# A change to a kernel

A Trainium2 kernel in raw Bass for eight cores. Each change is traced through the code before it is run; then its result is given, and at the end why.

## The inputs

From the reference program:

~~~python
kernel_name = 'mk_conv_attn_hybrid_d2_conv_nchw256_r2_8dfcd2'
~~~

The reference program's inputs, by name, type and shape, before any split over the cores:

~~~text
x: float32 [16, 128, 32, 32]
L0_conv_key_v_input_reduction: float32 [16, 128, 32, 32]
L0_conv_Wq: float32 [256, 128]
L0_conv_gq: float32 [256]
L0_conv_bq: float32 [256]
L0_conv_mq: float32 [256]
L0_conv_vq: float32 [256]
L0_conv_Wkv: float32 [32, 128]
L0_conv_gkv: float32 [32]
L0_conv_bkv: float32 [32]
L0_conv_mkv: float32 [32]
L0_conv_vkv: float32 [32]
L0_conv_Wp: float32 [128, 256]
L0_conv_gp: float32 [128]
L0_conv_bp: float32 [128]
L0_conv_mp: float32 [128]
L0_conv_vp: float32 [128]
L1_attn_ln_a_g: float32 [4, 128]
L1_attn_ln_a_b: float32 [4, 128]
L1_attn_Wq: float32 [4, 128, 256]
L1_attn_Wk: float32 [4, 128, 256]
L1_attn_Wv: float32 [4, 128, 256]
L1_attn_Wg: float32 [4, 128, 24]
L1_attn_Wo: float32 [4, 256, 128]
L1_attn_ln_f_g: float32 [2, 128]
L1_attn_ln_f_b: float32 [2, 128]
L1_attn_W1: float32 [2, 128, 256]
L1_attn_b1: float32 [2, 256]
L1_attn_W2: float32 [2, 256, 128]
L1_attn_b2: float32 [2, 128]
L1_ffn_router_w: float32 [8, 128]
L1_ffn_w1: float32 [8, 128, 128]
L1_ffn_b1: float32 [8, 128]
L1_ffn_w2: float32 [8, 128, 128]
L1_ffn_b2: float32 [8, 128]
~~~

## The kernel

This version passes the check below. Parts that the changes do not touch are left out, as marked.

~~~python
from contextlib import ExitStack
import concourse.bass as bass
import concourse.mybir as mybir
import numpy as np
F32 = mybir.dt.float32
BF16 = mybir.dt.bfloat16
F32R = mybir.dt.float32r
U32 = mybir.dt.uint32
ALU = mybir.AluOpType
ACT = mybir.ActivationFunctionType
AX = mybir.AxisListType
P = 128
CORES = 8
BATCH, C, TOK = 16, 128, 1024
IMAGES = BATCH // CORES
H, DH = 8, 32
HD = H * DH
R = 4
NBLK = TOK // R
G = NBLK // P
T = G * R
HC = P // DH
CH = H // HC
LAYERS, FFNS = 4, 2
# ... lines 25 to 40 left out
FCOLS = FB2 + C
# ... lines 42 to 52 left out
def build(nc, x, constants, tri, iota8, nsa_w, ffn_w, conv_wq, conv_wp, conv_wkv, conv_bn,
          moe_w1, moe_w2, moe_rw, moe_b1, moe_b2, x1_store, out):
    ctx = ExitStack()
    with ctx:
# ... lines 57 to 63 left out
        ps = ctx.enter_context(nc.psum_tensor("ps", [P, 8, BANK], F32))
# ... lines 65 to 92 left out
        hn_head = sb("hn_head", [P, R, C])
# ... lines 94 to 109 left out
        vc = sb("vc", [P, G * HD])
        v_sel = sb("v_sel", [P, VSLOTS, BANK])
        x1s = [v_sel[:, 2 * b:2 * b + 2, :].rearrange("p s (t c) -> p (s t) c", c=C) for b in range(IMAGES)]
        xa = sb("xa", [P, IMAGES * T, C])
        stats = sb("stats", [P, IMAGES * T, 6])
        mv = sb("mv", [P, IMAGES * T, 2])
        veps = sb("veps", [P, IMAGES * T])
        rstd = sb("rstd", [P, IMAGES * T])
        hn = sb("hn", [P, T, C])
# ... lines 119 to 126 left out
        rstd_ready = sem("rstd_ready")
        normed = sem("normed")
        head_normed = sem("head_normed")
# ... lines 130 to 132 left out
        def moments(dve, src, tiles, slots, before):
            for t, m in zip(tiles, slots):
                nc.vector.bn_stats(stats[:, m, :], src[:, t, :]).then_inc(stats_ready, 1)
            for k, m in enumerate(slots):
                dve.wait_ge(stats_ready, before + k + 1)
                nc.vector.bn_aggr(mv[:, m, :], stats[:, m, :]).then_inc(moments_ready, 1)
# ... lines 139 to 155 left out
        with nc.Block() as block:
            @block.sync
            def _(sp):
                for dst, src in ((const[:], constants[:, 0:2 * P]), (mask_in, constants[:, C_MASK:C_MASK + HC * P]),
                                 (bn[:], conv_bn), (cwq_in, conv_wq.rearrange("(a p) c -> p a c", p=P)), (cwp_in, conv_wp),
                                 (cwkv_in, conv_wkv), (tri_in, tri), (iota[:], iota8), (xin, x[0])):
                    sp.dma_start(dst, src).then_inc(weights_in, 16)
                for dst, src in ((xins[1], x[1]), (w[:], nsa_w[:, 0:2, :]), (f_all[:], ffn_w), (mrw[:], moe_rw), (mb1[:], moe_b1), (mb2[:], moe_b2)):
                    sp.dma_start(dst, src).then_inc(layer_weights_in, 16)
# ... lines 165 to 199 left out
            def _(dve):
# ... lines 201 to 222 left out
                nc.vector.tensor_scalar(cwp_in, cwp_in, bn_inv[:, 2:3], None, ALU.mult).then_inc(folded, 1)
# ... lines 224 to 323 left out
        def conv_stage(b):
            xin, x1 = xins[b], x1s[b]
            with nc.Block() as block:
# ... lines 327 to 331 left out
                def _(dve):
# ... lines 333 to 345 left out
                    nc.vector.scalar_tensor_tensor(gsum[:, 1:2], gmv[:, 0:1], gmv[:, 0:1], gmv[:, 1:2],
                                                   ALU.mult, ALU.add).then_inc(gsum_ready, 1)
# ... lines 348 to 350 left out
                    nc.vector.scalar_tensor_tensor(gvar[:], gmom[:, 1:2], LN_EPS, gvar[:], ALU.add,
                                                   ALU.subtract).then_inc(gvar_ready, 1)
                    dve.wait_ge(grstd_ready, 1)
                    for g in range(G):
                        nc.vector.tensor_scalar(
                            yin[:, g * BANK:(g + 1) * BANK].rearrange("c (r n) -> c r n", r=R),
                            xin[:, g * BANK:(g + 1) * BANK].rearrange("c (n r) -> c r n", r=R),
                            gmom[:, 0:1], grstd[:, 0:1], ALU.subtract, ALU.mult).then_inc(y_ready, 1)
                    dve.wait_ge(kv_ready, 2)
                    nc.vector.tensor_reduce(kmax[:], kv_c[0:DH, :], AX.X, ALU.max, negate=True).then_inc(kmax_ready, 1)
                    for a in range(T // 2):
# ... lines 362 to 365 left out
                        nc.vector.tensor_tensor(
# ... lines 367 to 369 left out
                            ALU.subtract).then_inc(q_less, 1)
                    for a in range(T // 2):
# ... lines 372 to 377 left out
                        if a == T // 2 - 1:
                            dve.wait_ge(q_inverse, a + 1)
                            nc.vector.tensor_tensor(rows, rows, sums.unsqueeze(2).broadcast_to([P, 2 * H, DH]),
                                                    ALU.mult).then_inc(q_soft_last, 1)
# ... lines 382 to 390 left out
                    for g in range(G):
                        dve.wait_ge(rstd_ready, g + 1)
                        for t in HALVES[g]:
                            if b == 0:
                                nc.vector.tensor_scalar(hn[:, t, :], x1[:, t, :], mv[:, t, 0:1], rstd_both[:, 1, t:t + 1],
                                                        ALU.subtract, ALU.mult).then_inc(normed, 1)
                            nc.vector.tensor_scalar(xa[:, T * b + t, :], x1[:, t, :], mv[:, t, 0:1], rstd_both[:, 0, t:t + 1],
                                                    ALU.subtract, ALU.mult).then_inc(normed, 1)
                    dve.wait_ge(normed, (2 if b == 0 else 1) * T)
                @block.gpsimd
                def _(pool):
                    pool.wait_ge(gvar_ready, 1)
                    nc.gpsimd.tensor_tensor(grstd[:], gvar[:], minus_half[:, 0:1], ALU.pow).then_inc(grstd_ready, 1)
                    for a in range(T // 2 - 1):
# ... lines 405 to 407 left out
                        nc.gpsimd.tensor_tensor(rows, rows, qsum[:, two, :].rearrange("p t h -> p (t h)").unsqueeze(2)
                                                .broadcast_to([P, 2 * H, DH]), ALU.mult).then_inc(q_soft, 1)
                    for g in range(G):
# ... lines 411 to 416 left out
                        nc.gpsimd.tensor_tensor(rstd_both[:, :, some], var_both[:, :, some],
                                                minus_half[:].rearrange("p (a t) -> p a t", a=2)[:, :, some], ALU.pow).then_inc(rstd_ready, 1)
                @block.tensor
                def _(pe):
# ... lines 421 to 426 left out
                    for t in range(T):
                        dst = ps[:, 2 + t // 2, (t % 2) * HD:(t % 2 + 1) * HD]
# ... lines 429 to 459 left out
                    for g in range(G):
                        pe.wait_ge(att_ready, CH * (g + 1))
                        for r in range(R):
                            dst = ps[:, 2 + g, r * C:(r + 1) * C]
                            lo = g * BANK + r * P
                            for a in range(CH):
                                nc.tensor.matmul(dst, big_b[:, a, lo:lo + P], cwp[:, a, :], start=(a == 0), stop=False)
                            nc.tensor.matmul(dst, ones_rows[:], cbp[:], start=False, stop=False)
                            last = nc.tensor.matmul(
                                dst, xin[:, g * BANK:(g + 1) * BANK].rearrange("c (n r) -> c r n", r=R)[:, r, :],
# ... lines 470 to 583 left out
        GROUPS = IMAGES * G
# ... lines 585 to 594 left out
        SEGS = LAYERS * IMAGES * G
        PER = R * CH
        UNITS = SEGS * PER
        TILES = SEGS * R
        KBANK, XBANK, XBANKS = 2, 4, 4
# ... lines 600 to 610 left out
        def has_ffn(seg):
            return layer_of(seg) % (LAYERS // FFNS) == LAYERS // FFNS - 1
        def ffn_of(seg):
            return layer_of(seg) // (LAYERS // FFNS)
        FFN_SEGS = [k for k in range(LAYERS * IMAGES * G) if has_ffn(k)]
        def fht_side(seg):
            return (seg + 1) % G if seg + 1 < SEGS else seg % G
        def columns(g):
            return hT[:].rearrange("c (r n) -> c r n", r=R)[:, :, g * P:(g + 1) * P]
# ... lines 620 to 628 stand in the diff
        for k in range(SEGS):
            nxt = PER * (k + 1)
            last = k == SEGS - 1
            places = [(UNITS, LAST_TAIL + n) for n in range(len(TAIL))] if last else [(nxt + n, place) for n, place in TAIL]
            at(places[0], ("ot", k, 0), ("ot", k, 1))
            at(places[1], ("wo", k, 0))
            if has_ffn(k):
# ... lines 636 to 638 left out
                at(places[5], ("ff2", k, 0))
        at((BEFORE, 0), ("ht", 0, 0), ("qt", 0, 0), ("kc", 0, 0))
        at((BEFORE, 1), ("qt", 0, 1))
        at((BEFORE, 2), ("qk", 0, R - 1), ("vg", 0, R - 1), *[("qk", 0, r) for r in range(R - 1)])
        at((BEFORE, 3), *[("vg", 0, r) for r in range(R - 1)], ("vc", 0, 0))
        for k in range(1, SEGS):
            for (n, place), job in HEAD:
# ... lines 646 to 648 left out
        for s in range(UNITS + 1):
            now, parts = s < UNITS, range(unit(s)[1] + 1)
# ... lines 651 to 654 left out
        for n in range(len(TAIL)):
            X_ORDER = X_ORDER + jobs_at(UNITS, LAST_TAIL + n)
        X_USE = {key: n for n, key in enumerate(X_ORDER)}
# ... lines 658 to 660 left out
        X_AFTER = [used_before(n, bank) for n, bank in enumerate(X_BANK)]
        LAST_KV = [max([(name, k, r) for name in ("qk", "vg") for r in range(R)], key=X_USE.get) for k in range(SEGS)]
        def x_bank(key):
            return ps[:, X_BANK[X_USE[key]], :]
        DVE_KEYS = ("wo", "ff2")
        ACT_USE = {key: n for n, key in enumerate([key for key in X_ORDER if key[0] not in DVE_KEYS])}
        def evacuated(eng, key):
            if key[0] in DVE_KEYS:
                eng.wait_ge(xa_ready, UPDATES.index(key) + 1)
            else:
                eng.wait_ge(act_out, ACT_USE[key] + 1)
        def read_out(eng, key):
            evacuated(eng, key)
# ... lines 674 to 684 left out
        CHUNKS_BEFORE = [sum(unit(v)[1] + 1 for v in range(u)) for u in range(UNITS + 1)]
# ... lines 686 to 693 left out
        WEIGHTED = [sum(weight_steps(m) for m in range(n)) for n in range(TILES + 1)]
        def terms_count(tile):
            return R + tile % R + 2 + (tile % R == 0)
        TERMED = [sum(2 + (m % R == 0) for m in range(n)) for n in range(TILES + 1)]
        gathers = ps[:, KBANK:KBANK + 2, :].rearrange("p b (h j k d) -> p (b h) j k d", h=2, j=R, k=2)
        OWN_ORDER = (0, 1, BEFORE, 2, 3)
        OWN_JOBS = []
        for k in range(SEGS):
            g = k % G
            slot = 0
            for r in OWN_ORDER:
                t, n = R * g + max(r, 0), max(r, 0) + 1
                q = q_tok[:, t, :].rearrange("p (h d) -> p h d", h=H).unsqueeze(1).broadcast_to([P, n, H, DH])
                if r == BEFORE:
                    keys, dst = kv_prev[:, g, 0, :].rearrange("p (h d) -> p h d", h=H).unsqueeze(1), lw[:, t, :, 0].unsqueeze(1)
                else:
                    keys, dst = kv[:, g, 0:n, 0, :].rearrange("p j (h d) -> p j h d", h=H), lg[:, t, :, 0:n].rearrange("p h j -> p j h")
                OWN_JOBS.append((r, n, slot, q, keys, dst))
# ... lines 712 to 715 left out
        NORMS = [("head", k) for k in range(G, GROUPS)]
        for k in range(SEGS):
            if has_ffn(k):
                NORMS.append(("ffn", k))
            if k + GROUPS < SEGS:
                NORMS.append(("head", k + GROUPS))
        FFN_NORMS = [k for what, k in NORMS if what == "ffn"]
        HEAD_NORMS = list(range(G, SEGS))
        UPDATES = [key for key in X_ORDER if key[0] in ("wo", "ff2")]
        UPDATES_PER_TAIL = 2
        def slots_of(seg):
            first = R * (seg % GROUPS)
            return range(first, first + R)
        FINISH = [("channels", 0), ("up", 0, 0), ("up", 0, 1), ("logits", 0), ("gelu", 0, 0), ("gelu", 0, 1),
                  ("down", 0, 0), ("up", 0, 2), ("tail", 0), ("route", 0), ("tail", 1), ("share", 0), ("down", 0, 1), ("gelu", 0, 2),
                  ("norm_ffn",), ("bias", 0), ("up", 0, 3), ("tail", 2), ("add", 0, 0), ("tail", 3), ("tail", 4), ("gelu", 0, 3),
                  ("down", 0, 2), ("up", 0, 4), ("add", 0, 1), ("leaky",), ("down", 0, 3), ("up", 0, 5), ("gelu", 0, 4),
                  ("add", 0, 2), ("rows", 1), ("add", 0, 3), ("tail", 5), ("gelu", 0, 5), ("norm", 1), ("down", 0, 4), ("up", 0, 6),
# ... lines 734 to 736 left out
        for m in range(1, GROUPS):
            more = m + 1 < GROUPS
            meanwhile = {0: [("bias", m)], 1: [("out", m - 1)]}
            if more:
                meanwhile[0] = meanwhile[0] + [("rows", m + 1)]
                meanwhile.update({2: [("norm", m + 1)], 3: [("channels", m + 1)], 4: [("logits", m + 1)], 5: [("route", m + 1)],
                                6: [("share", m + 1)]})
            for e in range(EXPERTS):
                FINISH += [("down", m, e)] + meanwhile.get(e, []) + [("add", m, e)]
                coming = (m, e + 2) if e + 2 < EXPERTS else (m + 1, e + 2 - EXPERTS)
                if coming[0] < GROUPS:
                    FINISH += [("up", *coming), ("gelu", *coming)]
        FINISH.append(("out", GROUPS - 1))
# ... lines 750 to 752 left out
        CHANNEL_BANKS = (1,) + (ROWS_BANK,) * (GROUPS - 1)
        OUT_BANK = XBANK + 2
        def last_tail(n):
            return jobs_at(UNITS, LAST_TAIL + n)
        def hidden(seg):
            first = R * (seg % GROUPS)
            return xa[:, first:first + R, :].rearrange("p t c -> p (t c)")
        def by_gpsimd(u):
            return u // CH < TILES - 1
        def values_times_weights(engine, u):
            seg, g, r, a, t = unit(u)
            return engine.tensor_tensor(
                terms[:, u // CH % 2, a * P:(a + 1) * P, 0:R].rearrange("p (h d) j -> p h j d", h=HC),
                v_sel[:, u % VSLOTS, :].rearrange("p (h j d) -> p h j d", h=HC, j=R),
                pt[:, t, a * HC:(a + 1) * HC, R:2 * R].unsqueeze(3).broadcast_to([P, HC, R, DH]), ALU.mult)
# ... lines 768 to 774 left out
        def kv_half(seg, part, a):
            return kv_part[:, seg % G, part, a * HC:(a + 1) * HC, :].rearrange("p h (x d) -> p h x d", d=DH)
        def low_part(eng, engine, seg, a, ready):
            eng.wait_ge(high_ready, CH * seg + a + 1)
            engine.tensor_tensor(kv_half(seg, 1, a), kv_whole(seg, a), kv_half(seg, 0, a).bitcast(F32),
                                 ALU.subtract).then_inc(ready, 1)
        def layers():
            with nc.Block() as block:
                @block.sync
                def _(sp):
                    def next_weights(i):
                        filled(sp, ("wo", GROUPS * i + GROUPS - 1, 0))
                        sp.dma_start(w[:, i % 2], nsa_w[:, (i + 2) % LAYERS, :]).then_inc(w_loaded, 16)
                        sp.wait_ge(w_loaded, 16 * (i + 1))
                    for k in range(SEGS):
                        g = k % G
                        evacuated(sp, max([("qk", k, R - 1), ("vg", k, R - 1)], key=X_USE.get))
# ... lines 792 to 795 left out
                        if k % GROUPS == 1 and 1 <= k // GROUPS < LAYERS - 1:
                            next_weights(k // GROUPS - 1)
                    sp.wait_ge(own_ready, OWN_STEPS * SEGS)
# ... lines 799 to 801 left out
                    for b in range(IMAGES):
                        sp.wait_ge(kdot_ready, UNITS - PER * (IMAGES - 1 - b))
# ... lines 804 to 958 left out
                def _(pe):
# ... lines 960 to 964 left out
                    def project(key):
# ... lines 966 to 968 left out
                        if name in ("ht", "fht"):
                            if name == "fht":
                                pe.wait_ge(normed, R * (FFN_NORMS.index(seg) + 1))
                            elif seg >= G:
                                pe.wait_ge(head_normed, R * (HEAD_NORMS.index(seg) + 1))
# ... lines 974 to 1012 left out
                        elif name == "ff2":
                            pe.wait_ge(leaky_ready, CH * (FFN_SEGS.index(seg) + 1))
# ... lines 1015 to 1023 left out
                    def score_matmuls(u):
# ... lines 1025 to 1031 left out
                        for c in range(g + 1):
                            dst = score_banks(u)[:, c, :]
                            last = nc.tensor.matmul(dst.rearrange("p (h n) -> p h n", h=HC), qT[:, a, t * P:(t + 1) * P],
                                                    k_blocks[:, a, :, c * P:(c + 1) * P], start=True, stop=c < g)
                        last = nc.tensor.matmul(dst, identb[:], maskb[:], start=False, stop=True)
                        last.then_inc(s_ready, 1)
                    def gather(u):
                        seg, g, r, a, t = unit(u)
                        evacuated(pe, ("hot", u, g))
                        if gathered_whole(u):
                            evacuated(pe, LAST_KV[seg])
# ... lines 1043 to 1049 left out
                        for h in range(HC):
                            dst = ps[:, KBANK + h // 2, (h % 2) * 2 * P:(h % 2 + 1) * 2 * P]
                            for c in range(g + 1):
                                one = chunks(hot, u)[:, c, h * P:(h + 1) * P]
                                if c == g and gathered_whole(u):
                                    last = nc.tensor.matmul(dst, one.bitcast(F32),
# ... lines 1056 to 1058 left out
                                for part in range(PARTS):
                                    last = nc.tensor.matmul(dst, one, kv_part[:, c, part, a * HC + h, :],
                                                            start=(c == 0 and part == 0), stop=(c == g and part == PARTS - 1))
# ... lines 1062 to 1067 left out
                    for s in range(UNITS + 1):
                        seg, g, r, a, t = unit(s)
                        now = s < UNITS
                        ahead = s + 1 < UNITS
                        project_all(s, 0)
                        if s % CH == 0 and s:
                            dst = free(("pvt", s // CH - 1, 0))
                            evacuated(pe, ("pv", s - 1, 0))
                            for half in range(CH):
                                last = nc.tensor.transpose(dst[:, half * P:(half + 1) * P], pv_t[:, half, :], ident)
                            last.then_inc(x_full, 1)
                        if now:
                            for c in range(g + 1):
                                dst = free(("e", s, c))
                                pe.wait_ge(exp_ready, HC * (s + 1))
                                for h in range(HC):
                                    last = nc.tensor.transpose(dst[:, h * P:(h + 1) * P],
                                                               e_tok[:, s % 2, h, c * P:(c + 1) * P], ident)
                                last.then_inc(x_full, 1)
                            if ahead:
                                score_matmuls(s + 1)
                        project_all(s, 1)
                        if now:
                            if s % PER == 0:
                                evacuated(pe, ("vc", seg, 0))
                            evacuated(pe, ("e", s, g))
                            dst = free(("pv", s, 0))
                            for c in range(g + 1):
                                for h in range(HC):
                                    lo = c * HD + (a * HC + h) * DH
                                    last = nc.tensor.matmul(dst[h * DH:(h + 1) * DH, 0:P], vc[:, lo:lo + DH],
# ... lines 1099 to 1103 left out
                        if now:
                            for c in range(g + 1):
                                dst = free(("hot", s, c))
                                pe.wait_ge(hot0_ready, CHUNKS_BEFORE[s] + c + 1)
                                for before in range(c):
                                    nc.tensor.matmul(dst, none_before, hot0[:, before, :], start=before == 0, stop=False)
                                nc.tensor.matmul(dst, first_only, hot0[:, c, :], start=c == 0, stop=True).then_inc(x_full, 1)
                        project_all(s, 3)
                    for step, *of in FINISH:
                        m = of[0] if of else 0
                        g = m % G
                        if step == "tail":
                            project_all(UNITS, LAST_TAIL + of[0])
                        elif step == "channels":
                            pe.wait_ge(row_normed, R * (m + 1))
                            if m == 0:
                                pe.wait_ge(exp_ready, HC * UNITS)
# ... lines 1121 to 1125 left out
                        elif step == "logits":
# ... lines 1127 to 1129 left out
                            else:
                                pe.wait_ge(kdot_ready, UNITS)
                                pe.wait_ge(v_out, UNITS)
# ... lines 1133 to 1136 left out
                        elif step == "share":
# ... lines 1138 to 1141 left out
                        elif step == "bias":
# ... lines 1143 to 1149 left out
                        elif step == "up":
# ... lines 1151 to 1159 left out
                        elif step == "down":
# ... lines 1161 to 1173 left out
                        elif step == "out":
# ... lines 1175 to 1183 left out
                def _(pool):
                    def own_products(seg, jobs):
                        for k in [OWN_STEPS * seg + job for job in jobs]:
                            r, n, slot, q, keys, dst = OWN_JOBS[k]
# ... lines 1188 to 1193 left out
                            else:
                                evacuated(pool, ("qk", seg, r))
                            nc.gpsimd.tensor_tensor(own_prod[:, slot:slot + n].rearrange("p j (h d) -> p j h d", h=H), q, keys,
                                                    ALU.mult).then_inc(own_mul, 1)
                    def norm(what, seg):
                        n = NORMS.index((what, seg))
                        tiles = slots_of(seg)
                        some = slice(tiles[0], tiles[-1] + 1)
                        pool.wait_ge(moments_ready, R * (n + 1))
# ... lines 1203 to 1208 stand in the diff
                        nc.gpsimd.tensor_tensor(rows, rows, f_all[:, ffn_of(seg), FB2:FB2 + C].unsqueeze(1).broadcast_to([P, R, C]),
                                                ALU.add).then_inc(offset_ready, 1)
                    def blocks_term(tile, n):
                        evacuated(pool, ("pvt", tile, 0))
                        nc.gpsimd.tensor_tensor(
                            terms[:, tile % 2, :, n].rearrange("p (h d) -> p h d", h=H),
                            pv_out[:, tile % PVSLOTS, :].rearrange("p (h d) -> p h d", h=H),
                            scaled(tile).unsqueeze(2).broadcast_to([P, H, DH]), ALU.mult).then_inc(term_ready, 1)
                    def own_terms(tile, n):
                        seg, r = divmod(tile, R)
                        g = seg % G
                        nc.gpsimd.tensor_tensor(
# ... lines 1221 to 1223 left out
                            ALU.mult).then_inc(term_ready, 1)
# ... lines 1225 to 1227 left out
                    def open_gates(seg):
                        g = seg % G
                        evacuated(pool, LAST_KV[seg])
                        some = gates[:, R * g:R * (g + 1)].rearrange("p t a h -> p (t a h)")
                        nc.gpsimd.tensor_scalar(some, some, 1.0, None, ALU.add).then_inc(gates_ready, 1)
                        pool.wait_ge(gates_ready, seg + 1)
                    def selection_less(tile):
                        seg, r = divmod(tile, R)
                        t = R * (seg % G) + r
                        pool.wait_ge(smax_ready, tile + 1)
                        if tile >= 2:
                            pool.wait_ge(sel_sum, tile - 1)
                        nc.gpsimd.tensor_tensor(ls[:, tile % 2], lg[:, t], smax[:].unsqueeze(2).broadcast_to([P, H, 2 * R]),
                                                ALU.subtract).then_inc(ls_ready, 1)
                    def window_less(seg, half):
                        g = seg % G
                        for r in (2 * half, 2 * half + 1):
                            t = R * g + r
                            pool.wait_ge(win_max, R * seg + r + 1)
                            src = lg[:, t, :, r - 1:r + 1] if r else lw[:, t]
                            last = nc.gpsimd.tensor_tensor(lw[:, t], src, wmax[:, t].unsqueeze(2).broadcast_to([P, H, 2]), ALU.subtract)
                        last.then_inc(win_less, 1)
                    def own_arguments(seg):
                        g = seg % G
                        pool.wait_ge(mean_step, 3 * (seg + 1))
                        if seg:
                            pool.wait_ge(own_exp_ready, seg)
                        nc.gpsimd.tensor_tensor(own_arg[:, g], neg_best[:].unsqueeze(1).broadcast_to([P, 2, H]), neg_last[:, g],
                                                ALU.subtract).then_inc(own_arg_ready, 1)
                    def own_block_total(seg):
# ... lines 1258 to 1261 left out
                        chained(total_step, 2 * seg + 1, nc.gpsimd.tensor_tensor(total, total, own_exp[:, g, 1], ALU.mult))
                        chained(total_step, 2 * seg + 2, nc.gpsimd.tensor_tensor(total, total, own_exp[:, g, 0], ALU.add))
                    def gate(tile):
# ... lines 1265 to 1271 left out
                        nc.gpsimd.tensor_tensor(sums[:, t], sums[:, t], gates[:, t], ALU.mult).then_inc(gated, 1)
# ... lines 1273 to 1276 left out
                    def weights(tile):
# ... lines 1278 to 1280 left out
                        step = WEIGHTED[tile]
                        pool.wait_ge(inverse_ready, tile + 1)
                        nc.gpsimd.tensor_tensor(pt[:, t], ex[:, tile % 2], inverse[:, t, 1].unsqueeze(2).broadcast_to([P, H, 2 * R]),
                                                ALU.mult).then_inc(weight_step, 1)
                        nc.gpsimd.tensor_tensor(pw[:, t], lw[:, t], inverse[:, t, 2].unsqueeze(2).broadcast_to([P, H, 2]),
                                                ALU.mult).then_inc(weight_step, 1)
                        step += 2
                        if r == R - 1:
                            nc.gpsimd.tensor_tensor(cw[:, tile % CWSLOTS, :], inverse[:, t, 0], own_exp[:, g, 1], ALU.mult).then_inc(weight_step, 1)
                            nc.gpsimd.tensor_tensor(own_w[:], inverse[:, t, 0], own_exp[:, g, 0], ALU.mult).then_inc(weight_step, 1)
                            step += 2
                            pool.wait_ge(weight_step, step)
                            chained(weight_step, step + 1, nc.gpsimd.tensor_scalar(own_w[:], own_w[:], 1.0 / R, None, ALU.mult))
                            chained(weight_step, step + 2, nc.gpsimd.tensor_tensor(
                                pt[:, t, :, 0:R], pt[:, t, :, 0:R], own_w[:].unsqueeze(2).broadcast_to([P, H, R]), ALU.add))
                        else:
                            if g == 0:
                                nc.gpsimd.tensor_scalar(cw[:, tile % CWSLOTS, :], inverse[:, t, 0], not_first[:, 0:1], None,
                                                        ALU.mult).then_inc(weight_step, 1)
                                step += 1
                            pool.wait_ge(weight_step, step)
                        if r:
                            last = nc.gpsimd.tensor_tensor(pt[:, t, :, r - 1:r + 1], pt[:, t, :, r - 1:r + 1], pw[:, t], ALU.add)
# ... lines 1304 to 1310 stand in the diff
                        buf = terms[:, tile % 2]
                        n = R
                        if tile >= 2:
                            pool.wait_ge(o_ready, tile - 1)
                        if by_gpsimd(CH * tile):
# ... lines 1316 to 1330 stand in the diff
                            nc.gpsimd.tensor_tensor(
                                buf[:, :, n].rearrange("p (h d) -> p h d", h=H),
                                kv_prev[:, g, 1, :].rearrange("p (h d) -> p h d", h=H),
                                pw[:, t, :, 0].unsqueeze(2).broadcast_to([P, H, DH]), ALU.mult).then_inc(term_ready, 1)
                            n += 1
                        blocks_term(tile, n)
                    def row_norm(m):
                        pool.wait_ge(row_moments, R * (m + 1))
                        nc.gpsimd.tensor_scalar(veps[:, group(m)], mv[:, group(m), 1], LN_EPS, None, ALU.add).then_inc(row_veps, 1)
                        pool.wait_ge(row_veps, m + 1)
                        nc.gpsimd.tensor_tensor(rstd[:, group(m)], veps[:, group(m)], minus_half[:, group(m)], ALU.pow).then_inc(row_rstd, 1)
                    pool.wait_ge(layer_weights_in, 16 * LATE_LOADS)
                    own_products(0, range(3))
                    open_gates(0)
                    window_less(0, 0)
                    selection_less(0)
                    for tile in range(TILES):
                        seg, r = divmod(tile, R)
                        ahead = seg + 1 < SEGS
                        if r < 2:
                            own_products(seg, [3 + r])
                        if r == R - 1:
                            if ahead:
                                own_products(seg + 1, range(3))
                            own_block_total(seg)
                        gate(tile)
# ... lines 1357 to 1377 stand in the diff
                        nc.gpsimd.tensor_tensor(gap[:, some], euler[:, some], gap[:, some], ALU.pow).then_inc(gap_exp, 1)
                    for step, *of in FINISH:
                        if step == "route":
# ... lines 1381 to 1386 stand in the diff
                @block.vector
                def _(dve):
                    steps = 0
                    def link(ins):
                        nonlocal steps
                        steps += 1
                        ins.then_inc(chain, 1)
                        dve.wait_ge(chain, steps)
                    def block_mean(seg):
                        evacuated(dve, ("ht", seg, 0))
# ... lines 1397 to 1400 left out
                    def largest(u):
                        if u < UNITS:
                            dve.wait_ge(s_ready, u + 1)
                            nc.vector.tensor_reduce(max_of(u), scores(u), AX.XY, ALU.max, negate=True).then_inc(negmax_ready, 1)
                    def candidates(u, c):
# ... lines 1406 to 1409 left out
                        evacuated(dve, ("e", u, c))
                        nc.vector.tensor_scalar(hot0[:, c, :], x_bank(("e", u, c)), e_top[:, 0:1], None,
                                                ALU.is_ge).then_inc(hot0_ready, 1)
                    def selected_products(u):
# ... lines 1414 to 1416 left out
                        nc.vector.tensor_tensor(prod[:, u % 2], gathers[:, :, :, 0, :],
                                                q.unsqueeze(2).broadcast_to([P, HC, R, DH]), ALU.mult).then_inc(kdot_ready, 1)
# ... lines 1419 to 1431 left out
                    def selection_max(tile):
# ... lines 1433 to 1435 left out
                        dve.wait_ge(own_ready, OWN_STEPS * seg + OWN_ORDER.index(r) + 1)
# ... lines 1437 to 1442 left out
                    def selected_values(u):
                        dve.wait_ge(weight_step, WEIGHTED[TILES])
                        dve.wait_ge(v_out, u + 1)
                        values_times_weights(nc.vector, u).then_inc(vdot_ready, 1)
                    def reciprocals(tile):
                        t = local(tile)[3]
                        dve.wait_ge(gated, tile + 1)
                        nc.vector.reciprocal(inverse[:, t], sums[:, t]).then_inc(inverse_ready, 1)
                    def add_terms(tile):
                        seg, g, r, t = local(tile)
                        dve.wait_ge(term_ready, TERMED[tile + 1])
                        if by_gpsimd(CH * tile):
                            dve.wait_ge(vdot_pool, CH * (tile + 1))
                        else:
                            dve.wait_ge(vdot_ready, CH)
                        if r == 0 and seg:
                            filled(dve, ("ot", seg - 1, CH - 1))
                        nc.vector.tensor_reduce(o_tok[:, r, :], terms[:, tile % 2, :, 0:terms_count(tile)],
                                                AX.X, ALU.add).then_inc(o_ready, 1)
                    def own_scores(seg, jobs):
                        for k in [OWN_STEPS * seg + job for job in jobs]:
                            _, n, slot, _, _, dst = OWN_JOBS[k]
                            dve.wait_ge(own_mul, k + 1)
                            nc.vector.tensor_reduce(dst, own_prod[:, slot:slot + n].rearrange("p j (h d) -> p j h d", h=H),
                                                    AX.X, ALU.add).then_inc(own_ready, 1)
                    def own_block_score(seg):
# ... lines 1469 to 1472 left out
                        nc.vector.tensor_scalar(neg_last[:, g, 0], neg_last[:, g, 0], -1.0 / R, None, ALU.mult).then_inc(mean_step, 1)
# ... lines 1474 to 1497 left out
                    def add_to_residual(key):
                        seg = key[1]
                        filled(dve, key)
                        if key[0] == "ff2":
                            dve.wait_ge(offset_ready, FFN_SEGS.index(seg) + 1)
                        nc.vector.tensor_tensor(hidden(seg), x_bank(key), hidden(seg), ALU.add).then_inc(xa_ready, 1)
                        norm = ("head", seg + GROUPS) if key[0] == "ff2" or not has_ffn(seg) else ("ffn", seg)
# ... lines 1505 to 1519 stand in the diff
                            nc.vector.scalar_tensor_tensor(z_buf[:, a, :], z_buf[:, a, :], 0.01, z_buf[:, a, :],
                                                           ALU.mult, ALU.max).then_inc(leaky_ready, 1)
                    def expert_rows(m):
                        some = group(m)
                        dve.wait_ge(x1_back, 16 * (m // G + 1))
                        dve.wait_ge(xa_ready, UPDATES.index(("ff2", SEGS - GROUPS + m, 0)) + 1)
                        link(nc.vector.tensor_tensor(x2[:, some], x2[:, some], xa[:, some], ALU.add))
                        for t in slots_of(m):
                            nc.vector.bn_stats(stats[:, t, :], x2[:, t, :]).then_inc(row_stats, 1)
                        for t in slots_of(m):
                            dve.wait_ge(row_stats, t + 1)
                            nc.vector.bn_aggr(mv[:, t, :], stats[:, t, :]).then_inc(row_moments, 1)
                    def expert_norm(m):
# ... lines 1533 to 1535 left out
                        for r, t in enumerate(slots_of(m)):
                            nc.vector.tensor_scalar(hn2[:, R * (m % G) + r, :], x2[:, t, :], mv[:, t, 0:1], rstd[:, t:t + 1],
                                                    ALU.subtract, ALU.mult).then_inc(row_normed, 1)
                        dve.wait_ge(row_normed, R * (m + 1))
                        link(nc.vector.tensor_tensor(x2[:, group(m)], x2[:, group(m)], hn2[:, group(m % G)], ALU.add))
                    def route(m):
# ... lines 1542 to 1550 left out
                        nc.vector.tensor_tensor(gap[:, some], rmax[:, some, 1], rmax[:, some, 0], ALU.subtract).then_inc(gap_ready, 1)
# ... lines 1552 to 1556 left out
                        for k, pick in enumerate((pick0, pick1)):
# ... lines 1558 to 1563 left out
                        link(nc.vector.tensor_tensor(share1[:, some], gap[:, some], share0[:, some], ALU.mult))
                        for part, pick in ((share0, pick0), (share1, pick1)):
                            ins = nc.vector.tensor_tensor(pick[:, some], pick[:, some],
                                                          part[:, some].unsqueeze(2).broadcast_to([P, R, EXPERTS]), ALU.mult)
# ... lines 1568 to 1572 left out
                    own_scores(0, range(3))
                    window_max(0, 0)
                    for k in range(G, GROUPS):
                        moments(dve, xa, slots_of(k), slots_of(k), R * NORMS.index(("head", k)))
                    for s in range(UNITS + 4):
                        now = s < UNITS
                        seg, q = s // PER, s % PER
                        tail = seg - 1 if now and seg >= 1 else None
                        ahead = seg + 1 if now and seg + 1 < SEGS else None
                        ffn = tail is not None and has_ffn(tail)
                        if now:
# ... lines 1584 to 1599 stand in the diff
                            if q == 2 and seg:
                                own_scores(seg, range(3))
                                window_max(seg, 0)
                            if q == 4:
                                own_scores(seg, [3])
                            if q == 6:
                                own_scores(seg, [4])
# ... lines 1607 to 1623 stand in the diff
                                window_sum(tile // R, tile % R // 2)
                            selection_sum(tile)
# ... lines 1626 to 1631 stand in the diff
                            selection_max(tile)
                        if s == UNITS - 1:
                            expert_rows(0)
                        if s == UNITS:
                            evacuated(dve, ("e", UNITS - 2, G - 1))
                            expert_norm(0)
                    for step, *of in FINISH:
                        m = of[0] if of else 0
                        if step == "tail":
# ... lines 1641 to 1648 stand in the diff
                            expert_rows(m)
                        elif step == "norm":
                            expert_norm(m)
                        elif step == "route":
                            route(m)
                        elif step == "bias":
                            dve.wait_ge(b2_ps, m + 1)
                            rows = x2[:, group(m)].rearrange("p t c -> p (t c)")
                            nc.vector.tensor_tensor(rows, ps[:, LOGITS_BANK, :], rows, ALU.add).then_inc(acc_ready, 1)
                        elif step == "add":
# ... lines 1659 to 1662 left out
                            for r in range(R):
# ... lines 1664 to 1666 left out
                                nc.vector.scalar_tensor_tensor(x2[:, at, :], ps[:, DOWN_BANK + k % 2, r * C:(r + 1) * C], share[:, t, e:e + 1],
                                                               x2[:, at, :], ALU.mult, ALU.add).then_inc(down_used, 1)
# ... lines 1669 to 1688 left out
def kernel(**inputs):
# ... lines 1690 to 1702 left out
    ffn = np.zeros((P, FFNS, FCOLS), np.float32)
    ffn[:, :, F1:F1 + FF] = L("W1").transpose(1, 0, 2)
    ffn[:, :, F2:F2 + CH * C] = L("W2").reshape(FFNS, CH, P, C).transpose(2, 0, 1, 3).reshape(P, FFNS, CH * C)
    ffn[:, :, FB1:FB1 + CH] = L("b1").reshape(FFNS, CH, P).transpose(2, 0, 1)
    ffn[:, :, FB2:FB2 + C] = L("b2")
    ffn[:, :, FLNG], ffn[:, :, FLNB] = L("ln_f_g").T, L("ln_f_b").T
# ... lines 1709 to 1715 left out
    shared = {
        "constants": const, "tri": tri, "iota8": iota8,
        "nsa_w": nsa, "ffn_w": ffn,
# ... lines 1719 to 1733 left out
~~~

## The check

Each version is built for the chip and then run in the instruction-level simulator with its race detector on. The run must end, and the outputs must be finite and agree with the reference within bounds. A version can fail by a data race, a semaphore race, a deadlock, NaN or inf, wrong values, a read of memory that it has not written, or a refusal by the build. The simulator fills memory that was never written with NaN and refuses most reads of bytes that still belong to an earlier tile. The race detector takes semaphore waits and drains, with what follows from them, as order. Queue order serves between TensorE's matmuls and transposes, except in the row-tile case below; on another engine it does not order a compute instruction's write after an earlier compute instruction's read, whatever the distance. It also counts as data races, when nothing orders them, two engines on one PSUM bank and 32-partition quadrant, reads included; two matmuls from different row tiles of one tiling mode into one bank and quadrant; and two Pool instructions in which different Q7 cores both read or both write the same 16 partitions, the cores being counted from each operand's start partition. A wait on an engine's compute instruction covers its earlier compute instructions. Most reads of SBUF or PSUM bytes last written under another tensor's name are refused, padding included.

## Change 1, to the kernel above

~~~diff
--- before.py
+++ after.py
@@ -620,9 +620,9 @@
         JOBS = {}
         def at(place, *jobs):
             JOBS.setdefault(place, []).extend(jobs)
-        TAIL = ((4, 0), (4, 2), (6, 0), (6, 2), (6, 3), (7, 2))
-        HEAD = (((-3, 3), "ht"), ((-2, 0), "qt 0"), ((-2, 1), "qt 1"), ((-2, 3), "kc"), ((-2, 3), "qk 0"),
-                ((-1, 0), "qk 3"), ((-1, 2), "vg 3"), ((-1, 3), "qk 1"), ((-1, 3), "vg 0"), ((0, 0), "vc"), ((0, 0), "qk 2"),
+        TAIL = ((4, 0), (4, 2), (6, 1), (6, 3), (7, 1), (7, 3))
+        HEAD = (((-4, 3), "ht"), ((-3, 1), "qt 0"), ((-3, 2), "qt 1"), ((-2, 2), "kc"), ((-2, 2), "qk 0"),
+                ((-2, 3), "qk 3"), ((-1, 1), "vg 3"), ((-1, 2), "vc"), ((-1, 2), "qk 1"), ((-1, 3), "vg 0"), ((0, 1), "qk 2"),
                 ((0, 2), "vg 1"), ((0, 3), "vg 2"))
         def jobs_at(u, place):
             return JOBS.get((u, place), [])
@@ -1203,6 +1203,16 @@
                         nc.gpsimd.tensor_scalar(veps[:, some], mv[:, some, 1], LN_EPS, None, ALU.add).then_inc(veps_ready, 1)
                         pool.wait_ge(veps_ready, n + 1)
                         nc.gpsimd.tensor_tensor(rstd[:, some], veps[:, some], minus_half[:, some], ALU.pow).then_inc(rstd_ready, 1)
+                    def normalise(what, seg, dst, ready):
+                        pool.wait_ge(rstd_ready, NORMS.index((what, seg)) + 1)
+                        for r, m in enumerate(slots_of(seg)):
+                            nc.gpsimd.tensor_scalar(dst[:, r, :], xa[:, m, :], mv[:, m, 0:1], rstd[:, m:m + 1],
+                                                    ALU.subtract, ALU.mult).then_inc(ready, 1)
+                    def ffn_norm(seg):
+                        normalise("ffn", seg, hn[:, R * (seg % G):R * (seg % G + 1)], normed)
+                    def head_norm(seg):
+                        evacuated(pool, ("ht", seg - 1, 0))
+                        normalise("head", seg, hn_head, head_normed)
                     def ffn_offset(seg):
                         rows = xa[:, slots_of(seg)[0]:slots_of(seg)[-1] + 1, :]
                         pool.wait_ge(normed, R * (FFN_NORMS.index(seg) + 1))
@@ -1304,7 +1314,7 @@
                         else:
                             last = nc.gpsimd.tensor_tensor(pt[:, t, :, 0], pt[:, t, :, 0], pw[:, t, :, 1], ALU.add)
                         chained(weight_step, WEIGHTED[tile + 1], last)
-                    def terms_of(tile, meanwhile=()):
+                    def terms_of(tile):
                         seg, r = divmod(tile, R)
                         g = seg % G
                         t = R * g + r
@@ -1316,15 +1326,6 @@
                             for u in (CH * tile, CH * tile + 1):
                                 pool.wait_ge(v_out, u + 1)
                                 values_times_weights(nc.gpsimd, u).then_inc(vdot_pool, 1)
-                        if r == 1:
-                            window_less(seg, 1)
-                            own_arguments(seg)
-                        if tile + 1 < TILES:
-                            selection_less(tile + 1)
-                        if r == R - 1 and seg + 1 < SEGS:
-                            window_less(seg + 1, 0)
-                        for part in meanwhile:
-                            part()
                         own_terms(tile, n)
                         n += r + 1
                         if r == 0:
@@ -1357,21 +1358,30 @@
                         weights(tile)
                         if tile == TILES - 2:
                             row_norm(0)
-                        meanwhile = []
+                        terms_of(tile)
+                        if r == 1:
+                            window_less(seg, 1)
+                            own_arguments(seg)
+                        if r == R - 1 and ahead:
+                            open_gates(seg + 1)
+                            window_less(seg + 1, 0)
+                        if tile + 1 < TILES:
+                            selection_less(tile + 1)
                         if tile == 0:
-                            meanwhile = [lambda: [norm("head", k) for k in range(G, GROUPS)]]
+                            for k in range(G, GROUPS):
+                                norm("head", k)
                         if r == 0 and seg:
                             if has_ffn(seg - 1):
-                                meanwhile = [lambda: norm("ffn", seg - 1)]
+                                norm("ffn", seg - 1)
+                                ffn_norm(seg - 1)
+                                ffn_offset(seg - 1)
                             elif seg - 1 + GROUPS < SEGS:
-                                meanwhile = [lambda: norm("head", seg - 1 + GROUPS)]
-                        if r == 2 and seg and has_ffn(seg - 1) and seg - 1 + GROUPS < SEGS:
-                            meanwhile = [lambda: norm("head", seg - 1 + GROUPS)]
-                        terms_of(tile, meanwhile)
-                        if r == R - 1 and ahead:
-                            open_gates(seg + 1)
-                        if r == 0 and seg and has_ffn(seg - 1):
-                            ffn_offset(seg - 1)
+                                norm("head", seg - 1 + GROUPS)
+                        if r == R - 1:
+                            if seg and has_ffn(seg - 1) and seg - 1 + GROUPS < SEGS:
+                                norm("head", seg - 1 + GROUPS)
+                            if seg + G < SEGS:
+                                head_norm(seg + G)
                     def gap_exponential(m):
                         some = group(m % G)
                         pool.wait_ge(gap_ready, m + 1)
@@ -1381,6 +1391,7 @@
                             gap_exponential(of[0])
                         elif step == "norm_ffn":
                             norm("ffn", SEGS - 1)
+                            ffn_norm(SEGS - 1)
                             ffn_offset(SEGS - 1)
                         elif step == "rows":
                             row_norm(of[0])
@@ -1505,15 +1516,6 @@
                         if norm in NORMS:
                             dve.wait_ge(xa_ready, UPDATES.index(key) + 1)
                             moments(dve, xa, slots_of(seg), slots_of(seg), R * NORMS.index(norm))
-                    def normalise(what, seg, dst, ready):
-                        dve.wait_ge(rstd_ready, NORMS.index((what, seg)) + 1)
-                        for r, m in enumerate(slots_of(seg)):
-                            nc.vector.tensor_scalar(dst[:, r, :], xa[:, m, :], mv[:, m, 0:1], rstd[:, m:m + 1],
-                                                    ALU.subtract, ALU.mult).then_inc(ready, 1)
-                    def ffn_norm(seg):
-                        normalise("ffn", seg, hn[:, R * (seg % G):R * (seg % G + 1)], normed)
-                    def head_norm(seg):
-                        normalise("head", seg, hn_head, head_normed)
                     def leaky(seg):
                         for a in range(CH):
                             evacuated(dve, ("ff1", seg, a))
@@ -1584,16 +1586,17 @@
                             candidates(s, 0)
                             candidates(s, 1)
                         largest(s + 1)
-                        if s % CH == 0 and 4 <= s <= UNITS + 2:
-                            reciprocals((s - 4) // CH)
-                        if q == 6 and ahead is not None:
+                        if s == UNITS + 2:
+                            selected_values(UNITS - 2)
+                            selected_values(UNITS - 1)
+                        if q == 0 and G <= seg <= SEGS and has_ffn(seg - 2) and s <= UNITS:
+                            add_to_residual(("ff2", seg - 2, 0))
+                        if s % CH and s >= 5:
+                            add_terms((s - 5) // CH)
+                        if q == 5 and ahead is not None:
                             block_mean(ahead)
-                        if q == 1 and ahead is not None and ahead >= G:
-                            head_norm(ahead)
                         if q == 7 and ffn:
                             leaky(tail)
-                        if s % CH and s >= 5 and q == R - 1:
-                            add_terms((s - 5) // CH)
                         if now:
                             if q in (2, 3):
                                 low_part(dve, nc.vector, seg, q - 2, low_ready)
@@ -1607,17 +1610,8 @@
                                 own_block_score(seg)
                                 window_max(seg, 1)
                         if tail is not None:
-                            if q == 5 and ffn:
-                                ffn_norm(tail)
                             if q == 4:
                                 add_to_residual(("wo", tail, 0))
-                            if ffn and q == 7:
-                                add_to_residual(("ff2", tail, 0))
-                        if s == UNITS + 2:
-                            selected_values(UNITS - 2)
-                            selected_values(UNITS - 1)
-                        if s % CH and s >= 5 and q != R - 1:
-                            add_terms((s - 5) // CH)
                         if s % CH and 3 <= s <= UNITS + 1:
                             tile = (s - 3) // CH
                             if tile % CH == 0:
@@ -1626,6 +1620,8 @@
                         if 1 <= s <= UNITS:
                             selected_products(s - 1)
                             selected_scores(s - 1)
+                        if s % CH and 3 <= s <= UNITS + 1:
+                            reciprocals((s - 3) // CH)
                         if s % CH == 0 and 2 <= s <= UNITS:
                             tile = (s - 2) // CH
                             hide_first(tile)
@@ -1641,8 +1637,6 @@
                             for key in last_tail(of[0]):
                                 if key in UPDATES:
                                     add_to_residual(key)
-                        elif step == "norm_ffn":
-                            ffn_norm(SEGS - 1)
                         elif step == "leaky":
                             leaky(SEGS - 1)
                         elif step == "rows":
~~~

### Trace

1. Hunks in order.
 - TAIL/HEAD: moves `fht`, `ff1`, `ff2`, `ht`, `qt`, `kc`, `qk`, `vg` and `vc` jobs on TensorE, hence X_ORDER and the banks handed out.
 - Pool helpers: `normalise`, `ffn_norm`, `head_norm` now run on GpSimd. They write `hn` and `hn_head`, and increment `normed` and `head_normed`.
 - `terms_of`: loses `meanwhile`, `window_less`, `own_arguments` and `selection_less`.
 - Pool tile loop: those calls follow `terms_of`, with the norms after them.
 - FINISH on Pool: gains `ffn_norm(SEGS - 1)`.
 - Vector: the normalise helpers are removed.
 - Vector loop: `selected_values`, the `ff2` residual add, `add_terms`, `block_mean` and `reciprocals` move.
 - Vector FINISH: loses `norm_ffn`.

2. Numbers: G=2, R=4, CH=2, GROUPS=4, SEGS=16, PER=8, UNITS=128, TILES=64. FFN segments are 4-7 and 12-15.

3. Are the new Pool operands legal? `tensor_scalar(dst[:, r, :], xa[:, m, :], mv[:, m, 0:1], rstd[:, m:m + 1], ...)` has SBUF operands only and two pointer scalars, both from tensors made with the same default dtype. GpSimd touches no PSUM here. Legal as printed.

4. Can `hn_head` be overwritten while TensorE reads it? `head_norm(k)` first does `evacuated(pool, ("ht", seg - 1, 0))`, which follows the previous `ht` transposes. It runs at the end of tile 4(k-2)+3, and `ht k` stands at unit 8k-4 behind `pe.wait_ge(head_normed, ...)`. For k=2 that is tile 3 against unit 12. Ordered both ways.

5. `hn`: `ffn_norm(6)` reuses the half that `fht 4` read at unit 46. Pool waits on moments of ffn 6, which Vector makes after `filled(dve, ("wo", 6, 0))` at unit 60. That wait covers TensorE's earlier reads.

6. Do `mv`, `rstd` or `xa` get rewritten under Pool's reads? After `head_norm(k)`, the next residual add of that group waits on `wo k`, which descends from `ht k` and so from `head_normed`. After `ffn_norm(k)`, `ffn_offset` waits `normed`, and the `ff2` add waits `offset_ready`. Pool's next `rstd` write waits on moments made after those. Closed.

7. Does the moments count still match NORMS? `wo 4` is added at s=44, `ff2 4` at s=48, `wo 5` at s=52. Pool asks ffn 4 at tile 20, head 8 at tile 23, ffn 5 at tile 24. NORMS gives ffn 4, head 8, ffn 5. The orders agree.

8. Does the moved Pool work starve Vector? `reciprocals(t)` is at s=2t+3, after `selection_sum(t)` there. `selection_less(t)` ends tile t-1, whose weights need s=2t+1. `add_terms(t)` is at s=2t+5, and `terms_of(t)` needs `o_ready` from `add_terms(t-2)` at s=2t+1. `window_less(seg, 1)` needs q=6; `window_sum` for it is at q=7. No cycle between these two engines; first trip t=0 and last t=63 follow the same offsets.

9. Earlier `kc` at (-2,2): scores for unit 8k-1 are issued in unit 8k-2 before place 1, so the later projection's evacuation cannot precede those reads of `k_blocks`. `vc` at (-1,2): the pv matmuls of unit 8k-1 come right after place 1. The exact point of place 2 is left out, but it lies in the range following them. `block_mean` at q=5 follows `ht` at 8k-4, place 3.

10. Now `ff2`. Its TAIL place is (7,3): `at(places[5], ("ff2", k, 0))`. For k=5, nxt=48, so it is unit 55, place 3. The HEAD entry ((-1,3), "vg 0") for segment 7 is also unit 55, place 3, appended later. TensorE's order from there is `ff2 5`, `vg 7 0`, then in unit 56: nothing at place 0, `pvt 27`, `e 56 0`, `e 56 1`. Segment 7 has g=1, so both e chunks exist.

11. Which banks do these use? `XBANK, XBANKS = 4, 4`, four banks taken through `free(key)` and `X_AFTER`, the previous user of that bank. The line that fills X_BANK is left out. The names (`X_USE` numbering uses, a bank per use) fit rotation by use number. In rotation `ff2 5` is use n, `vg` n+1, `pvt` n+2, `e 56 0` n+3, `e 56 1` n+4, so the last returns to the bank of `ff2`.

12. Who releases `ff2`? `evacuated` for a key in DVE_KEYS waits `xa_ready`, raised by `add_to_residual`. In the changed Vector loop this is `if q == 0 and G <= seg <= SEGS and has_ffn(seg - 2)`: for k=5 it is s=56. Before it, in the same iteration, come `candidates(s, 0)`, `candidates(s, 1)` and `largest(s + 1)`. `candidates(56, 1)` does `evacuated(dve, ("e", u, c))`, i.e. waits until ScalarE has copied out `e 56 1`.

13. So under rotation TensorE holds `e 56 1` until Vector adds `ff2 5`, and Vector's queue holds that add behind the wait for `e 56 1`. PSUM details apart, the Trainium skill describes VectorE's queue as strict FIFO, so the add cannot go ahead. That is a cycle.

14. Does it trip earlier, at k=4? s=48, segment 6, g=0: use n+4 is `qk 2` at (0,1), issued after `e 48 0` and the scores of unit 49. Vector passes `candidates` and `largest` and then adds `ff2 4`. No stop there. The even segment survives and the odd one stops.

15. Did the old placement avoid it? There `ff2` stood at (7,2) and the add at q=7 of the same unit. The uses after it are `vg 3`, `hot` twice, then `qk 1` as the fourth. Vector's add at s=55 needed only e chunks issued before `ff2`. No cycle, consistent with the passing version.

16. `wo` remains at (4,2), added at q=4 of the same unit; its followers `hot`, `hot`, `ht` are not needed before the add. Last trip: `ff2 14` at unit 127 is added at s=128, where no e chunk exists. Both clean.

17. Weighing: races on the moved normalisation close through steps 4 to 7. The one serious finding is the wait cycle at s=56, certain on every schedule if banks rotate; the unseen assignment line is the remaining doubt. The forecast is a deadlock.

Verdict before the run: it deadlocks (chance of passing: 30 in 100).

### Result

The version deadlocked.

~~~text
DeadlockException: Deadlock detected!
simulate(): machine quiescent with 8 timeline(s) still parked — deadlock:
  Core 0: PE waits for DVE, DVE waits for ACT, ACT waits for PE.
  Core 0: PE is stuck at I-7248 (EventSemaphore, just before kernel.py:1084): xa_ready (Sem182) is 7 and must be >= 8. DVE I-15296 (TensorTensor, kernel.py:1514) would add 1, but comes 3 instructions after I-15291, where DVE is stuck; 16 more instructions would add to it.
  Core 0: DVE is stuck at I-15291 (TensorScalarPtr, kernel.py:1422): act_out (Sem145) is 364 and must be >= 365. ACT I-2313 (Activation, kernel.py:816) would add 1, but ACT is stuck at it; 475 more instructions would add to it.
  Core 0: ACT is stuck at I-2313 (Activation, kernel.py:816): x_full (Sem144) is 372 and must be >= 373. PE I-7252 (Matmult, kernel.py:1084) would add 1, but comes 4 instructions after I-7248, where PE is stuck; 491 more instructions would add to it.
  Core 0: SP is stuck at I-816 (DMACopy, kernel.py:792): act_out (Sem145) is 364 and must be >= 418. ACT I-2313 (Activation, kernel.py:816) would add 1, but ACT is stuck at it; 475 more instructions would add to it.
  Core 0: PL is stuck at I-12629 (EventSemaphore, just before kernel.py:1250): smax_ready (Sem170) is 27 and must be >= 28. DVE I-15319 (TensorReduce, kernel.py:1450) would add 1, but comes 16 instructions after I-15291, where DVE is stuck; 36 more instructions would add to it.
~~~

## Trying a fix

Steps 10 to 13 found it: TensorE's `xa_ready` 7 of 8 is the missing `ff2 5` add, Vector's `act_out` 364 of 365 is `candidates(56, 1)`, and ScalarE's `x_full` 372 of 373 is `e 56 1`. Vector must add `ff2` before waiting for those chunks.

~~~diff
--- before.py
+++ after.py
@@ -1583,4 +1583,6 @@
                         ahead = seg + 1 if now and seg + 1 < SEGS else None
                         ffn = tail is not None and has_ffn(tail)
+                        if q == 0 and G <= seg <= SEGS and has_ffn(seg - 2) and s <= UNITS:
+                            add_to_residual(("ff2", seg - 2, 0))
                         if now:
                             candidates(s, 0)
@@ -1590,6 +1592,4 @@
                             selected_values(UNITS - 2)
                             selected_values(UNITS - 1)
-                        if q == 0 and G <= seg <= SEGS and has_ffn(seg - 2) and s <= UNITS:
-                            add_to_residual(("ff2", seg - 2, 0))
                         if s % CH and s >= 5:
                             add_terms((s - 5) // CH)
~~~

The add keeps its iteration and its place among the updates, so the counts hold. It waits for `ff2`, which TensorE issues before `e 56 0`, and for `offset_ready`, which Pool raises after tile 24 without needing unit 56. The bank is thus released before `candidates(56, 1)` waits. No new tie is visible; the remaining risk is a race or a cycle that this deadlock hid in the moved projections or Pool work. Chance of passing: 77 in 100.

The patched version passed the check.

The run confirms the order and shows no second fault in the simulator; it was not run on a chip. Moving both lines cures the fault and keeps the later `ff2` place. The cause's "before waiting for those chunks" asks too much: `e 56 0` holds another bank, so the wait for it may precede the add. The wait for `e 56 1` must follow the add, and so must the wait of `largest(57)`, because TensorE issues the scores of unit 57 after `e 56 1`.

## Why change 1 failed

The rule comes from the code, with the rotation inferred because the line that fills `X_BANK` is left out: with four rotating banks, the fourth use after a job waits for that job's evacuation. No earlier wait on the evacuating engine may then need that fourth use, or anything that TensorE issues behind it. The message shows the wait itself: TensorE, about to write `e 56 1`, needs the eighth `xa_ready`.

Before the change, the `ff2` add ran at q=7 of the unit that issued it, behind chunks that TensorE had already transposed, so the release did not depend on the bank's next user. A chip would hang too: the same semaphore counts are waited for there, and the Trainium skill states that VectorE's queue is strict FIFO.

The trace in hindsight. The forecast of a deadlock was right, by the real cause. Steps 10 to 13 decided it. `x_full` 373 less `act_out` 365 leaves the eight updates through `ff2 5`, and use 372 less 368 is four, which agrees with the guessed rotation.

Step 15 is false for k=5: "`hot` twice, then `qk 1` as the fourth". Unit 55 lies in segment 6, g=0, with one `hot`; taking the old `vg 3` first, the fourth is `vg 0`. The conclusion stands.

Step 16 is false for odd k: "its followers `hot`, `hot`, `ht`". Unit 52 has g=0, so one `hot`, `ht`, then `e 53 0`. It is false for k=14 too: segment 16 does not exist, so no `ht` follows and `e 125 0` takes its place. None of these is needed before the add, so the conclusion stands.

Step 8 is loose in "`selection_less(t)` ends tile t-1": in tile 0, and in many tiles with r=0 or r=3, norms follow it. The offsets that the step compares are unchanged.

Steps 9 and 11 rested on left-out lines; the message supports step 11. The patched version removes the cycle and passes, which agrees with steps 4 to 8 finding no other fault.

To carry over. When a job that takes a rotating PSUM bank is moved, or its evacuation is, find the bank's next user, for both parities of g. Check that no wait ahead of the evacuation on its queue needs that user, or anything that TensorE issues after it.
